# A change to a kernel

A Trainium2 kernel in raw Bass. Each change is traced through the code before it is run; then its result is given, and at the end why.

## The inputs

From the reference program:

~~~python
kernel_name = 'mk_gnn_preln_d2_gnn_r8_570a43'
~~~

The reference program's inputs, by name, type and shape:

~~~text
x: float32 [6250, 160]
src: int32 [100000]
dst: int32 [100000]
edge_attr_16: float32 [100000, 16]
edge_attr_4: float32 [100000, 4]
node_vec1: float32 [6250, 1]
L0_gnn_wm000: float32 [64, 1, 64]
L0_gnn_wm011: float32 [64, 1, 32]
L0_gnn_wm101: float32 [32, 1, 32]
L0_gnn_wm110: float32 [32, 1, 64]
L0_gnn_lm0: float32 [64, 64]
L0_gnn_lm1: float32 [32, 32]
L0_gnn_wu000: float32 [64, 64, 64]
L0_gnn_wu011: float32 [64, 32, 32]
L0_gnn_wu101: float32 [32, 64, 32]
L0_gnn_wu110: float32 [32, 32, 64]
L0_gnn_lu0: float32 [64, 64]
L0_gnn_lu1: float32 [32, 32]
L1_gnn_W_ss: float32 [64, 64]
L1_gnn_W_sv: float32 [64, 32]
L1_gnn_W_vs: float32 [32, 32]
L1_gnn_W_vv: float32 [32, 64]
L1_gnn_W_rad: float32 [160, 16]
L1_gnn_b_rad: float32 [160]
L1_gnn_L_s: float32 [64, 64]
L1_gnn_L_v: float32 [32, 32]
~~~

## The kernel

This version passes the check below. Parts that the changes do not touch are left out, as marked.

~~~python
from contextlib import ExitStack
import concourse.bass as bass
from concourse import mybir
import numpy as np
P = 128
N, E = 6250, 100000
F, S, V = 160, 64, 32
NB = -(-N // P)
NBE = NB + NB % 2
NN = NB * P
EC = -(-E // P)
EN = EC * P
SW = 2 * P
W = (EN + NB * (SW - 1)) // SW
W = -(-W // 20) * 20
Q = -(-W // P)
R0, R1 = 8, 32
# ... lines 18 to 22 left out
A0 = F + 6 * V + F
RH = 3 * V + F
XU = 3 * V + A0
TM = S + 3 * V + 3 * V
TW = TM + 3 * V
# ... lines 28 to 33 stand in the diff
HG = -(-NB // 4)
assert KC * P == A0
WB = 0
# ... lines 37 to 39 left out
WG = WF + 2 * F
W110 = WG + GZ
WC = W110 + 8 * S
WS = WC + V
C_ID, C_TRI, C_ONE, C_IOTA, C_WIN = 0, P, 2 * P, 3 * P, 4 * P
C_PAIR = 4 * P + Q
CW = C_PAIR + S
EPS = 1e-5
def program(nc, xin, rec0, rec1, key0, key1, wsmall, wscale, wbig, const, out):
    f32, i32 = mybir.dt.float32, mybir.dt.int32
    ALU, ACT, AX = mybir.AluOpType, mybir.ActivationFunctionType, mybir.AxisListType
    ds = bass.ds
    ctx = ExitStack()
    with ctx:
        ctx.enter_context(nc.allow_non_contiguous_dma(reason="short tables"))
        def sb(name, shape, dt=f32):
            return ctx.enter_context(nc.sbuf_tensor(name, shape, dt))
        def sem(name):
            return ctx.enter_context(nc.semaphore(name))
        hD = nc.dram_tensor("h_rows", [NN, RH], f32).ap()
# ... lines 60 to 67 stand in the diff
        hS = sb("hS", [P, NB, F])
        RW = (TSLOTS * XU + 2 * P) * 4
        room = sb("room", [P, RW])
        ws = sb("ws", [P, WS])
        cst = sb("cst", [P, CW])
        base = sb("base", [P, W])
        rw0 = sb("rw0", [P, PSLOTS, 4, R0], i32)
        rwz = sb("rwz", [P, 2, 4, RZ])
# ... lines 76 to 82 stand in the diff
        def early(words):
            at[0] += words
            return acc[:, at[0] - words:at[0]]
        keys, blki, blkf, rank, posi = (early(EC) for _ in range(5))
        eq = [early(EC) for _ in range(2)]
# ... lines 88 to 108 stand in the diff
        x0_t, x0_t_sb, c_mm, c_sb = sem("x0_t"), sem("x0_t_sb"), sem("c_mm"), sem("c_sb")
        dv = sem("dv")
        dv_cnt = [sem(f"dv_cnt{l}") for l in range(2)]
        dv_rank = [sem(f"dv_rank{l}") for l in range(2)]
        dv_bn = sem("dv_bn")
        piece = [[sem(f"piece{l}{h}") for h in range(2)] for l in range(2)]
# ... lines 115 to 127 stand in the diff
        wbig_in, u_x_in = sem("wbig_in"), sem("u_x_in")
        agg_c, agg_t, agg_t_sb, agg_mm, agg_sb = sem("agg_c"), sem("agg_t"), sem("agg_t_sb"), sem("agg_mm"), sem("agg_sb")
# ... lines 130 to 142 left out
        xu = room[:, 0:TSLOTS * 4 * XU].rearrange("p (s c f) -> p s c f", s=TSLOTS, c=4)
# ... lines 144 to 180 left out
        sc = late(2 * 4 * F).rearrange("p (s c f) -> p s c f", s=2, c=4)
        mg = late(2 * 4 * F).rearrange("p (s c f) -> p s c f", s=2, c=4)
        gt = late(2 * 4 * F).rearrange("p (s c f) -> p s c f", s=2, c=4)
        mq = late(2 * 4 * 6 * V).rearrange("p (s c f) -> p s c f", s=2, c=4)
        azt = late(2 * 2 * P).rearrange("p (s f) -> p s f", s=2)
        rw1 = late(PSLOTS * 4 * R1).bitcast(i32).rearrange("p (s c r) -> p s c r", s=PSLOTS, c=4)
        def loop(eng, n0, n1):
            return eng.Fori(n0, n1)
# ... lines 189 to 200 left out
        def pair_turns(eng, one):
            for s in range(PSLOTS):
                one(0, s)
            with loop(eng, 1, PTURNS - 1) as it:
                for s in range(PSLOTS):
                    one(it, s)
            for s in range(PSLOTS):
                one(PTURNS - 1, s)
        def at_least(eng, sem, value):
            if not isinstance(value, int) or value > 0:
                eng.wait_ge(sem, value)
# ... lines 212 to 219 left out
        block = ctx.enter_context(nc.Block())
        def store_positions(sp, l, part):
# ... lines 222 to 227 stand in the diff
                if not first:
                    sp.wait_ge(sent[0][h], j * (16 * CH))
                sp.dma_start(spos[:, h, :], posD[0][:, ds(k * CH, CH)]).then_inc(piece[0][h], 16)
                sp.dma_start(srec[:, h, 0:CH * R0], rec0[:, ds(k * (CH * R0), CH * R0)]).then_inc(piece[0][h], 16)
            sp.wait_ge(pos_stored, 16 * (part + 1))
            if part == 0:
                for h in range(2):
                    one(0, h, True)
            with loop(sp, *((1, EARLY // 2), (EARLY // 2, PIECES // 2))[part]) as j:
# ... lines 237 to 273 stand in the diff
                sp.dma_start(tD[ds(b * P, P), :], tS).then_inc(u_t_out, 16)
            def one(b, first):
                if not first:
                    sp.wait_ge(y_done, b)
                sp.dma_start(xb, xin[ds(b * P, P), :]).then_inc(u_x_in, 16)
                if not first:
                    rows(b - 1)
                sp.wait_ge(y_done, b + 1)
                sp.dma_start(x2D[ds(b * P, P), :], y).then_inc(u_x2_out, 16)
            one(0, True)
            with loop(sp, 1, NB) as b:
                one(b, False)
            rows(NB - 1)
        @block.sync
# ... lines 288 to 304 stand in the diff
            store_positions(sp, 0, 1)
            store_tables(0)
            send(sp, 1)
            for part in range(2):
# ... lines 309 to 321 stand in the diff
                sp.dma_start(fx[p], x2D[ds(b * P, P), :]).then_inc(f_x_in[p], 16)
# ... lines 323 to 329 stand in the diff
        @block.gpsimd
        def _(pool):
            def scatter(l, load):
                r = (R0, R1)[l]
                def one(j, h):
                    pool.wait_ge(piece[l][h], (j + 1) * 32)
                    pool.sem_inc(pool_go, 1)
                    for k in range(CH):
                        nc.gpsimd.indirect_dma_start(
                            out=eD[l], out_offset=bass.IndirectOffsetOnAxis(ap=spos[:, h, k:k + 1], axis=0),
                            in_=srec[:, h, k * r:(k + 1) * r], in_offset=None).then_inc(sent[l][h], 16)
                if load:
                    def fetch(j, h, first):
# ... lines 343 to 345 left out
                        pool.dma_start(spos[:, h, :], posD[l][:, ds(k * CH, CH)]).then_inc(piece[l][h], 16)
                        pool.dma_start(srec[:, h, 0:CH * r], rec1[:, ds(k * (CH * r), CH * r)]).then_inc(piece[l][h], 16)
# ... lines 348 to 361 left out
                else:
                    with loop(pool, 0, PIECES // 2) as j:
                        for h in range(2):
                            one(j, h)
            def rows_of(table, dst, idx, done):
                nc.gpsimd.indirect_dma_start(out=dst, out_offset=None, in_=table,
# ... lines 368 to 389 stand in the diff
            pair_turns(pool, gather1)
        @block.vector
        def _(dve):
            v = nc.vector
            class Steps:
                def __init__(self, s, start=0):
                    self.s, self.n, self.start = s, 0, start
                def inc(self, ins):
                    self.n += 1
                    ins.then_inc(self.s, 1)
                def link(self, ins):
# ... lines 401 to 415 stand in the diff
                with loop(dve, 0, NBE) as b:
                    dve.wait_ge(dv_cnt[l], b + 1)
                    v.tensor_scalar(eq[0], blkf, iota[:, ds(b, 1)], 0.0, ALU.is_equal, ALU.add,
                                    accum_out=cnt[:, ds(b, 1)]).then_inc(dv_cnt[l], 1)
                dve.wait_ge(dv_cnt[l], NBE + 1)
                c.inc(v.memset(junk[:, 0:1], 0.0))
                dve.wait_ge(dv, c.n)
# ... lines 423 to 432 stand in the diff
                    per = 4 - part
                    v.tensor_scalar(eq[0][:, 0:m], blkf[:, lo:hi], iota[:, 0:1], None, ALU.is_equal).then_inc(dv_rank[l], 1)
                    with loop(dve, 0, NBE // 2) as j:
                        for h in range(2):
# ... lines 437 to 439 left out
                            v.tensor_tensor_scan(run[h][:, 0:m], ones[:, 0:1].to_broadcast((P, m)), eq[h][:, 0:m],
                                                 off[:, ds(b, 1)], ALU.mult, ALU.add).then_inc(dv_rank[l], 1)
# ... lines 442 to 444 left out
                            v.copy_predicated(rank[:, lo:hi], eq[h][:, 0:m].bitcast(i32), run[h][:, 0:m]).then_inc(dv_rank[l], 1)
                            if part == 0:
                                v.tensor_copy(off[:, ds(b, 1)], run[h][:, m - 1:m]).then_inc(dv_rank[l], 1)
                    steps += per * NBE
# ... lines 449 to 471 stand in the diff
            ranks(0)
            dve.wait_ge(in_ws, 32)
            c.link(v.tensor_tensor(ws[:, :], ws[:, :], scl, ALU.mult))
            dve.wait_ge(in_x, 16)
            with loop(dve, 0, NB) as b:
                v.bn_stats(stats[:, ds(b, 1), :].rearrange("p b s -> p (b s)"),
                           xs[:, ds(b, 1), :].rearrange("p b s -> p (b s)")).then_inc(dv_bn, 1)
# ... lines 479 to 486 left out
            v.tensor_tensor(var, var, tmpn, ALU.add).then_inc(var_ready, 1)
            dve.wait_ge(std_ready, 1)
            c.link(v.reciprocal(rstd, tmpn))
            def over(a):
                return a.rearrange("p (b o) -> p b o", o=1).to_broadcast((P, NB, F))
            c.link(v.tensor_tensor(hS[:, :, :], xs, over(mean), ALU.subtract))
            c.link(v.tensor_tensor(hS[:, :, :], hS[:, :, :], over(rstd), ALU.mult))
# ... lines 494 to 501 stand in the diff
            def rows_in(it, s):
                return (it * (PSLOTS // TSLOTS) + s // TSLOTS + 1) * 64
# ... lines 504 to 540 stand in the diff
            def finish(b, k, first=False):
                po = ps[:, 7, 0:F]
                if k == 0:
                    dve.wait_ge(u_x_in, (b + 1) * 16)
                    v.tensor_tensor(xb, xb, hS[:, ds(b, 1), :].rearrange("p b f -> p (b f)"), ALU.add).then_inc(u_fin, 1)
                elif k == 1:
# ... lines 547 to 551 left out
                    v.scalar_tensor_tensor(y[:, S:F].rearrange("p (w k) -> p k w", k=3),
                                           o1s.rearrange("p (k w) -> p k w", k=3), 1.0 / 64,
                                           po[:, S:F].rearrange("p (w k) -> p k w", k=3), ALU.mult, ALU.add).then_inc(u_fin, 1)
                    dve.wait_ge(u_fin, b * U_FIN + 1)
                    v.tensor_tensor(y[:, 0:S], po[:, 0:S], xb[:, 0:S], ALU.add).then_inc(u_fin, 1)
                elif k == 2:
                    dve.wait_ge(u_fin, b * U_FIN + 3)
                    v.tensor_tensor(y[:, S:F], y[:, S:F], xb[:, S:F], ALU.add).then_inc(y_done, 1)
# ... lines 560 to 567 left out
                elif k == 5:
                    dve.wait_ge(u_fin, b * U_FIN + 7)
                    v.tensor_scalar(mv[:, 2:3], mv[:, 1:2], EPS, None, ALU.add).then_inc(u_var, 1)
            def normalised(b, k):
# ... lines 572 to 574 left out
                elif k == 1:
                    dve.wait_ge(u_norm, b * 2 + 1)
                    v.tensor_scalar(hb, y, mv[:, 0:1], mv[:, 3:4], ALU.subtract, ALU.mult).then_inc(u_norm, 1)
# ... lines 578 to 580 left out
            def node(b, p, first=False):
# ... lines 582 to 607 left out
                def out1(u):
# ... lines 609 to 613 left out
                    v.tensor_tensor(mb.rearrange("p (k j w) -> p k j w", k=3, w=V),
                                    ps[:, u % 2, :].rearrange("p (o j w) -> p o j w", o=1, w=V).to_broadcast((P, 3, 16, V)),
                                    cf.to_broadcast((P, 3, 16, V)), ALU.mult).then_inc(z1_used, 1)
# ... lines 617 to 620 left out
                def behind(part, k):
# ... lines 622 to 664 left out
            dve.wait_ge(tab_in, 96)
# ... lines 666 to 723 stand in the diff
                at_least(dve, f_out[p], i * 16)
                v.tensor_tensor(fo[p], ps[:, 6 + p, 0:F], fx[p], ALU.add).then_inc(f_done, 1)
            def sum_h(b, p):
                at_least(dve, f_t, b - 1)
                v.tensor_tensor(fh[p], acc1[:, ds(b * F, F)], hS[:, ds(b, 1), :].rearrange("p b f -> p (b f)"),
                                ALU.add).then_inc(f_add, 1)
            def next_sum(b, p, i):
                if not (isinstance(b, int) and b == NB - 1):
                    sum_h(b + 1, 1 - p)
            sum_h(0, 0)
            output_pairs(dve, next_sum, total)
# ... lines 735 to 740 stand in the diff
            act.dma_start(keys.bitcast(i32), key1).then_inc(in_key[1], 16)
# ... lines 742 to 745 left out
            for g in range(HG):
# ... lines 747 to 751 left out
                a.activation(hC[:, 4 * g:4 * g + n, :].rearrange("p b (w k) -> p b w k", k=3),
                             ps[:, 3 + g % 2, 0:n * V].rearrange("p (b w o) -> p b w o", b=n, o=1).to_broadcast((P, n, V, 3)),
                             ACT.Copy).then_inc(c_sb, 1)
            act.wait_ge(c_sb, HG)
# ... lines 756 to 766 stand in the diff
                                        scale=rw0[:, s, c, 5:6].bitcast(f32))
                last.then_inc(scaled[0], 1)
            act.wait_ge(tab_in, 48)
            pair_turns(act, dist)
            def copy_sums(b, first=False):
# ... lines 772 to 775 left out
                a.activation(ab, acc[:, ds(b * A0, A0)], ACT.Copy).then_inc(agg_c, 1)
# ... lines 777 to 794 left out
            def copy_h2(b):
# ... lines 796 to 798 left out
                a.activation(hS[:, ds(b, 1), :].rearrange("p b f -> p (b f)"), hb, ACT.Copy).then_inc(h2_kept, 1)
# ... lines 800 to 805 left out
            def node(b, p, first=False):
                last = isinstance(b, int) and b == NB - 1
# ... lines 808 to 836 left out
            def copy_halves(b, first=False):
                act.wait_ge(z0_mm, b * 8 + 8)
# ... lines 839 to 845 stand in the diff
            pairs(act, node)
# ... lines 847 to 880 stand in the diff
                act.wait_ge(f_t, b + 1)
                at_least(act, f_mm, b - 1)
# ... lines 883 to 886 left out
        def _(pe):
            t = nc.tensor
            def flip(dst, src):
                return t.matmul(dst, src, ident, start=True, stop=True)
# ... lines 891 to 900 stand in the diff
                at_least(pe, x0_t_sb, g - 1)
                for b in range(4 * g, min(4 * g + 4, NB)):
                    last = flip(ps[0:S, 1 + g % 2, (b - 4 * g) * P:(b - 4 * g + 1) * P], hS[:, b, 0:S])
                last.then_inc(x0_t, 1)
            def c_rows(g):
                pe.wait_ge(x0_t_sb, g + 1)
                at_least(pe, c_sb, g - 1)
                for k in range(min(4, NB - 4 * g)):
                    last = t.matmul(ps[:, 3 + g % 2, k * V:(k + 1) * V], x0T[g % 2][0:S, k * P:(k + 1) * P], ws[0:S, WC:WC + V],
                                    start=True, stop=True)
                last.then_inc(c_mm, 1)
            x0_flips(0)
            for g in range(HG):
# ... lines 914 to 931 stand in the diff
                for k in range(KC):
                    last = turn(ps[:, 5, k * P:k * P + P], ab[:, k * P:k * P + P])
                last.then_inc(agg_t, 1)
            def aggregate(b):
                pe.wait_ge(agg_t_sb, b + 1)
                for k in range(KC):
                    last = t.matmul(ps[:, 5, 0:F], aT[:, k * P:(k + 1) * P], ws[:, WB + k * F:WB + (k + 1) * F],
                                    start=(k == 0), stop=(k == KC - 1))
                last.then_inc(agg_mm, 1)
# ... lines 941 to 958 left out
            def halves(b):
                pe.wait_ge(u0_c, b + 1)
                t.matmul(ps[:, 7, 0:S], u0s, cst[:, C_PAIR:C_PAIR + S], start=False, stop=True).then_inc(u0_mm, 1)
            def node(b, p, first=False):
                last_block = isinstance(b, int) and b == NB - 1
                def g_turned(half):
# ... lines 965 to 967 left out
                    for c in range(4):
                        for k in (0, 2):
                            last = t.matmul(ps[:, 4, c * P:c * P + P], pz[:, k * 512 + c * P:k * 512 + c * P + P], ident,
                                            start=(k == 0), stop=(k == 2))
                    last.then_inc(g_t, 1)
                def z0_turned(j):
# ... lines 974 to 976 left out
                    for c in range(4):
                        last = turn(ps[:, 2 + j % 2, c * P:c * P + P], pz[:, 512 * (j % 3) + c * P:512 * (j % 3) + c * P + P])
                    last.then_inc(z0_t, 1)
                def z0_product(j):
                    pe.wait_ge(z0_t_sb, b * 8 + j + 1)
                    for c in range(4):
                        m = j * 4 + c
                        h = m % 2 * S
                        last = t.matmul(ps[h:h + S, 4, 0:P], w000[:, m * S:(m + 1) * S], cT[j % 2][:, c * P:c * P + P],
# ... lines 986 to 1039 left out
            pe.wait_ge(t_sb, NB - 1)
            h2_flips(NB - 1)
# ... lines 1042 to 1049 stand in the diff
                                        start=(cc == 0), stop=(cc == 1))
                last.then_inc(summed[1], 1)
# ... lines 1052 to 1065 stand in the diff
                    last = t.matmul(ps[:, 2 * t2 + w, 0:GZ], azt[:, t2, w * P:(w + 1) * P], ws[:, WG:WG + GZ], start=True, stop=True)
                last.then_inc(gate_mm, 1)
# ... lines 1068 to 1081 left out
            pe.wait_ge(gate_done, PAIRS)
# ... lines 1083 to 1093 left out
def place(ws, w000, w011, w101, w110, lm0, lm1, m000, m011, m101, m110, lu0, lu1, ss, sv, vs, vv, rad, bias, ls, lv, one_c=None):
# ... lines 1095 to 1133 left out
def kernel(**inputs):
# ... lines 1135 to 1139 left out
    one = lambda shape, value: _np.full(shape, value, _np.float32)
# ... lines 1141 to 1178 left out
~~~

## The check

Each version is built for the chip and then run in the instruction-level simulator with its race detector on. The run must end, and the outputs must be finite and agree with the reference within bounds. A version can fail by a data race, a semaphore race, a deadlock, NaN or inf, wrong values, a read of memory that it has not written, or a refusal by the build. The simulator fills memory that was never written with NaN and refuses most reads of bytes that still belong to an earlier tile. The race detector takes semaphore waits and drains, with what follows from them, as order. Queue order serves between TensorE's matmuls and transposes, except in the row-tile case below; on another engine it does not order a compute instruction's write after an earlier compute instruction's read, whatever the distance. It also counts as data races, when nothing orders them, two engines on one PSUM bank and 32-partition quadrant, reads included; two matmuls from different row tiles of one tiling mode into one bank and quadrant; and two Pool instructions in which different Q7 cores both read or both write the same 16 partitions, the cores being counted from each operand's start partition. A wait on an engine's compute instruction covers its earlier compute instructions. Most reads of SBUF or PSUM bytes last written under another tensor's name are refused, padding included.

## Change 1, to the kernel above

~~~diff
--- before.py
+++ after.py
@@ -28,6 +28,11 @@
 PSLOTS, TSLOTS = 10, 5
 PAIRS = W // 2
 PTURNS = PAIRS // PSLOTS
+HALF = PSLOTS // 2
+LEAD = 6
+DUM = 20
+FILLS = W * SW // (P * DUM)
+assert FILLS * P * DUM == W * SW and HALF == TSLOTS
 assert PTURNS * PSLOTS == PAIRS and PSLOTS % TSLOTS == 0 and PSLOTS % 2 == 0
 GZ = 2 * F + 2 * S
 KC = A0 // P
@@ -60,8 +65,8 @@
         tD = nc.dram_tensor("t_rows", [NN, TW], f32).ap()
         x2D = nc.dram_tensor("x2_rows", [NN, F], f32).ap()
         posD = [nc.dram_tensor(f"pos{l}", [P, EC], i32).ap() for l in range(2)]
-        eD = [nc.dram_tensor(f"sorted{l}", [EN + SW, r], i32).ap() for l, r in ((0, R0), (1, R1))]
-        tabD = [nc.dram_tensor(f"windows{l}", [2, Q * P], i32).ap() for l in range(2)]
+        eD = [nc.dram_tensor(f"sorted{l}", [W * SW, r], i32).ap() for l, r in ((0, R0), (1, R1))]
+        tabD = [nc.dram_tensor(f"windows{l}", [1, Q * P], i32).ap() for l in range(2)]
         baseD = [nc.dram_tensor(f"bases{l}", [1, Q * P], f32).ap() for l in range(2)]
         acc = sb("acc", [P, NB * A0])
         acc1 = acc[:, 0:NB * F]
@@ -76,7 +81,7 @@
         srec = sb("srec", [P, 2, CH * R1], i32)
         spos = sb("spos", [P, 2, CH], i32)
         keyp = sb("keyp", [P, TSLOTS, 4])
-        tab = sb("tab", [P, 2 * W], i32)
+        tab = sb("tab", [P, LEAD + W], i32)
         ps = ctx.enter_context(nc.psum_tensor("ps", [P, 8, 512], f32))
         ident, tri, ones, iota = (cst[:, c:c + P] for c in (C_ID, C_TRI, C_ONE, C_IOTA))
         at = [0]
@@ -88,21 +93,21 @@
         run = [early(EC) for _ in range(2)]
         scl = early(WS)
         xs = early(NB * F).rearrange("p (b f) -> p b f", f=F)
-        tail = early(2 * R1).bitcast(i32)
+        dummy = [early(DUM * r).bitcast(i32) for r in (R0, R1)]
         hC = early(NB * 3 * V).rearrange("p (b f) -> p b f", f=3 * V)
         x0T = [early(4 * P) for _ in range(2)]
-        cnt, off, tot, incl, exc, nwin, nwi, wend, pad, mask, junk = (early(NBE) for _ in range(11))
+        cnt, off, tot, exc, nwin, nwi, wend, mask, junk = (early(NBE) for _ in range(9))
         stats = early(NB * 6).rearrange("p (b s) -> p b s", s=6)
         mean, var, tmpn, rstd = (early(NB) for _ in range(4))
-        wb_, wst, wpad, wbase = (early(Q) for _ in range(4))
-        wsti, wbi = (early(Q).bitcast(i32) for _ in range(2))
+        wb_, wbase = (early(Q) for _ in range(2))
+        wbi = early(Q).bitcast(i32)
         assert at[0] <= NB * A0
         in_key = [sem(f"in_key{l}") for l in range(2)]
         in_x, in_c, in_ws = sem("in_x"), sem("in_c"), sem("in_ws")
         cnt_ready, off_ready = sem("cnt_ready"), sem("off_ready")
         pos_ready, pos_stored = sem("pos_ready"), sem("pos_stored")
         tabs_ready, tabs_stored = sem("tabs_ready"), sem("tabs_stored")
-        tail_ready, tail_stored = sem("tail_ready"), sem("tail_stored")
+        dummy_ready, filled = sem("dummy_ready"), [sem(f"filled{l}") for l in range(2)]
         var_ready, std_ready = sem("var_ready"), sem("std_ready")
         h_ready, h_stored = sem("h_ready"), sem("h_stored")
         acc_clear = sem("acc_clear")
@@ -115,13 +120,14 @@
         sent = [[sem(f"sent{l}{h}") for h in range(2)] for l in range(2)]
         tab_in = sem("tab_in")
         pool_go = sem("pool_go")
-        rec_in = [[sem(f"rec_in{l}{s}") for s in range(PSLOTS)] for l in range(2)]
+        rec_in = [[sem(f"rec_in{l}{h}") for h in range(2)] for l in range(2)]
         row_in = [[sem(f"row_in{l}{s}") for s in range(TSLOTS)] for l in range(2)]
         key_done = [sem(f"key_done{l}") for l in range(2)]
         scaled = [sem(f"scaled{l}") for l in range(2)]
         built = [sem(f"built{l}") for l in range(2)]
         summed = [sem(f"summed{l}") for l in range(2)]
         added = [sem(f"added{l}") for l in range(2)]
+        added_first = [sem(f"added_first{l}") for l in range(2)]
         attr_in, attr_t, attr_c, gate_mm, gate_done = sem("attr_in"), sem("attr_t"), sem("attr_c"), sem("gate_mm"), sem("gate_done")
         rwz_clear = sem("rwz_clear")
         e_mul, z_sum, v_add, s_add, msg = sem("e_mul"), sem("z_sum"), sem("v_add"), sem("s_add"), sem("msg")
@@ -222,6 +228,11 @@
             lo, hi = ((0, EARLY * CH), (EARLY * CH, EC))[part]
             sp.wait_ge(pos_ready, 2 * l + part + 1)
             sp.dma_start(posD[l][:, lo:hi], posi[:, lo:hi].bitcast(i32)).then_inc(pos_stored, 16)
+        def fill(eng, l):
+            eng.wait_ge(dummy_ready, l + 1)
+            r = (R0, R1)[l]
+            eng.dma_start(eD[l].rearrange("(p n m) r -> p n (m r)", p=P, m=DUM),
+                          dummy[l].rearrange("p (o f) -> p o f", o=1).to_broadcast((P, FILLS, DUM * r))).then_inc(filled[l], 16)
         def send(sp, part):
             def one(j, h, first):
                 k = j * 2 + h
@@ -237,37 +248,25 @@
                 for h in range(2):
                     one(j, h, False)
         def load_tables(sp, l):
-            sp.wait_ge(tabs_stored, 48 * (l + 1))
+            sp.wait_ge(tabs_stored, 32 * (l + 1))
             if l == 1:
-                sp.wait_ge(added[0], W)
-            sp.dma_start(tab[0:1, 0:W], tabD[l][0:1, 0:W]).then_inc(tab_in, 16)
-            sp.dma_start(tab[0:1, W:2 * W], tabD[l][1:2, 0:W]).then_inc(tab_in, 16)
+                sp.wait_ge(added[0], PAIRS)
+            sp.dma_start(tab[0:1, 0:LEAD], tabD[l][0:1, 0:LEAD]).then_inc(tab_in, 16)
+            sp.dma_start(tab[0:1, LEAD:LEAD + W], tabD[l][0:1, 0:W]).then_inc(tab_in, 16)
             sp.dma_start(base[:, :], baseD[l][0:1, 0:W].to_broadcast((P, W))).then_inc(tab_in, 16)
-            sp.wait_ge(tab_in, 48 * (l + 1))
-            sp.wait_ge(tail_stored, 32)
             for h in range(2):
                 sp.wait_ge(sent[l][h], 16 * CH * (PIECES // 2))
-        def windows0(sp):
-            def one(it, s):
-                q = it * PSLOTS + s
-                for w in range(2):
-                    start = sp.value_load(tab[0:1, ds(q * 2 + w, 1)], min_val=0, max_val=EN)
-                    if w == 0:
-                        at_least(sp, summed[0], q - PSLOTS + 1)
-                    sp.dma_start(rw0[:, s, 2 * w:2 * w + 2, :].rearrange("p c r -> p (c r)"),
-                                 eD[0][ds(start, SW), :].rearrange("(p c) r -> p (c r)", c=2)).then_inc(rec_in[0][s], 16)
-            pair_turns(sp, one)
-        def windows1(sp):
-            def one(it, s):
-                q = it * PSLOTS + s
-                for w in range(2):
-                    start = sp.value_load(tab[0:1, ds(q * 2 + w, 1)], min_val=0, max_val=EN)
-                    if w == 0:
-                        at_least(sp, scaled[1], q - PSLOTS + 1)
-                        at_least(sp, e_mul, q - PSLOTS + 1)
-                    sp.dma_start(rw1[:, s, 2 * w:2 * w + 2, :].rearrange("p c r -> p (c r)"),
-                                 eD[1][ds(start, SW), :].rearrange("(p c) r -> p (c r)", c=2)).then_inc(rec_in[1][s], 16)
-            pair_turns(sp, one)
+        def records(sp, l, rw, used):
+            def one(it, h):
+                at_least(sp, used, it * PSLOTS + (h - 1) * HALF)
+                sp.dma_start(rw[:, h * HALF:(h + 1) * HALF, :, :].rearrange("p s (w c) r -> p (s w) (c r)", w=2),
+                             eD[l][ds((it * 2 + h) * (HALF * 2 * SW), HALF * 2 * SW), :].rearrange("(q p c) r -> p q (c r)", p=P, c=2)
+                             ).then_inc(rec_in[l][h], 16)
+            for h in range(2):
+                one(0, h)
+            with loop(sp, 1, PTURNS) as it:
+                for h in range(2):
+                    one(it, h)
         def nodes_io(sp):
             def rows(b):
                 sp.wait_ge(t_sb, b + 1)
@@ -288,17 +287,13 @@
         def _(sp):
             sp.dma_start(keys.bitcast(i32), key0).then_inc(in_key[0], 16)
             sp.dma_start(cst[:, :], const).then_inc(in_c, 16)
+            fill(sp, 0)
             sp.dma_start(xs, xin.rearrange("(b p) f -> p b f", p=P)).then_inc(in_x, 16)
             sp.dma_start(ws[:, :], wsmall).then_inc(in_ws, 16)
             sp.dma_start(scl, wscale).then_inc(in_ws, 16)
-            sp.wait_ge(tail_ready, 3)
-            for l, r in ((0, R0), (1, R1)):
-                sp.dma_start(eD[l][EN:EN + SW, :].rearrange("(p c) r -> p (c r)", c=2),
-                             tail[:, 0:2 * r]).then_inc(tail_stored, 16)
             def store_tables(l):
                 sp.wait_ge(tabs_ready, l + 1)
-                sp.dma_start(tabD[l][0, :].rearrange("(q p) -> p q", p=P), wsti).then_inc(tabs_stored, 16)
-                sp.dma_start(tabD[l][1, :].rearrange("(q p) -> p q", p=P), wbi).then_inc(tabs_stored, 16)
+                sp.dma_start(tabD[l][0, :].rearrange("(q p) -> p q", p=P), wbi).then_inc(tabs_stored, 16)
                 sp.dma_start(baseD[l][0, :].rearrange("(q p) -> p q", p=P), wbase).then_inc(tabs_stored, 16)
             store_positions(sp, 0, 0)
             send(sp, 0)
@@ -309,13 +304,13 @@
                 store_positions(sp, 1, part)
             store_tables(1)
             load_tables(sp, 0)
-            windows0(sp)
+            records(sp, 0, rw0, summed[0])
             sp.wait_ge(summed[0], PAIRS)
             sp.dma_start(room[:, 0:S * S // 2 + V * V], wbig).then_inc(wbig_in, 16)
             nodes_io(sp)
             sp.wait_ge(u_t_out, 16 * NB)
             load_tables(sp, 1)
-            windows1(sp)
+            records(sp, 1, rw1, v_add)
             sp.wait_ge(u_x2_out, 16 * NB)
             def load(b, p, i):
                 at_least(sp, f_done, b - 1)
@@ -323,7 +318,7 @@
             def store(b, p, i):
                 sp.wait_ge(f_done, b + 1)
                 sp.dma_start(out[ds(b * P, P), :], fo[p]).then_inc(f_out[p], 16)
-            sp.wait_ge(added[1], W)
+            sp.wait_ge(added[1], PAIRS)
             output_pairs(sp, load, store)
             sp.wait_ge(f_out[0], 16 * (NB - NB // 2))
             sp.wait_ge(f_out[1], 16 * (NB // 2))
@@ -368,22 +363,25 @@
                                              in_offset=bass.IndirectOffsetOnAxis(ap=idx, axis=0)).then_inc(done, 16)
             def gather0(it, s):
                 q = it * PSLOTS + s
-                pool.wait_ge(rec_in[0][s], (it + 1) * 32)
+                if s % HALF == 0:
+                    pool.wait_ge(rec_in[0][s // HALF], (it + 1) * 16)
                 at_least(pool, summed[0], q - TSLOTS + 1)
                 pool.sem_inc(pool_go, 1)
                 for c in range(4):
                     rows_of(hD, xu[:, s % TSLOTS, c, 0:RH], rw0[:, s, c, 0:1], row_in[0][s % TSLOTS])
             def gather1(it, s):
                 q = it * PSLOTS + s
-                pool.wait_ge(rec_in[1][s], (it + 1) * 32)
-                at_least(pool, e_mul, q - TSLOTS + 1)
-                at_least(pool, scaled[1], q - TSLOTS + 1)
+                if s % HALF == 0:
+                    pool.wait_ge(rec_in[1][s // HALF], (it + 1) * 16)
+                at_least(pool, v_add, q - TSLOTS + 1)
                 pool.sem_inc(pool_go, 1)
                 for c in range(4):
                     rows_of(tD, tb[:, s % TSLOTS, c, :], rw1[:, s, c, 0:1], row_in[1][s % TSLOTS])
+            pool.wait_ge(filled[0], 16)
             scatter(0, False)
             pool.wait_ge(h_stored, 48)
             pair_turns(pool, gather0)
+            pool.wait_ge(filled[1], 16)
             scatter(1, True)
             pool.wait_ge(u_t_out, 16 * NB)
             pool.wait_ge(u_x2_out, 16 * NB)
@@ -401,15 +399,14 @@
                     self.inc(ins)
                     dve.wait_ge(self.s, self.start + self.n)
             c = Steps(dv)
-            c.inc(v.memset(tail, 0))
-            dve.wait_ge(dv, 1)
-            for k in (1, R0 + 1, R1 + 1):
-                v.memset(tail[:, k:k + 1], 2 * NN).then_inc(tail_ready, 1)
+            for l, r in ((0, R0), (1, R1)):
+                c.link(v.memset(dummy[l], 0))
+                v.memset(dummy[l].rearrange("p (m r) -> p m r", r=r)[:, :, 1:2], 2 * NN).then_inc(dummy_ready, 1)
             def ranks(l):
                 dve.wait_ge(in_key[l], 16)
                 if l:
                     dve.wait_ge(pos_stored, 32)
-                    dve.wait_ge(tabs_stored, 48)
+                    dve.wait_ge(tabs_stored, 32)
                 c.link(v.tensor_scalar(blki.bitcast(i32), keys.bitcast(i32), 7, None, ALU.arith_shift_right))
                 c.link(v.tensor_copy(blkf, blki.bitcast(i32)))
                 v.memset(junk[:, 2:3], 0.0).then_inc(dv_cnt[l], 1)
@@ -423,10 +420,14 @@
                 v.memset(junk[:, 0:1], 0.0).then_inc(cnt_ready, 1)
                 dve.wait_ge(off_ready, l + 1)
                 c.link(v.tensor_copy(tot, ps[:, 0, 64:64 + NBE]))
-                c.link(v.tensor_tensor_scan(incl, ones[:, 0:NBE], tot, 0.0, ALU.mult, ALU.add))
-                c.link(v.tensor_tensor(exc, incl, tot, ALU.subtract))
+                c.link(v.tensor_scalar(nwin, tot, float(SW - 1), None, ALU.add))
+                c.link(v.tensor_copy(nwi.bitcast(i32), nwin))
+                c.link(v.tensor_scalar(nwi.bitcast(i32), nwi.bitcast(i32), SW.bit_length() - 1, None, ALU.arith_shift_right))
+                c.link(v.tensor_copy(nwin, nwi.bitcast(i32)))
+                c.link(v.tensor_tensor_scan(wend, ones[:, 0:NBE], nwin, 0.0, ALU.mult, ALU.add))
+                c.link(v.tensor_tensor(exc, wend, nwin, ALU.subtract))
+                c.link(v.tensor_scalar(exc, exc, float(SW), -1.0, ALU.mult, ALU.add))
                 c.link(v.tensor_tensor(off, exc, ps[:, 0, 0:NBE], ALU.add))
-                c.link(v.tensor_scalar(off, off, -1.0, None, ALU.add))
                 steps = 1
                 for part, (lo, hi) in enumerate(((0, EARLY * CH), (EARLY * CH, EC))):
                     m = hi - lo
@@ -449,23 +450,12 @@
                     dve.wait_ge(dv_rank[l], steps)
                     steps += 1
                     v.tensor_copy(posi[:, lo:hi].bitcast(i32), rank[:, lo:hi]).then_inc(pos_ready, 1)
-                c.link(v.tensor_scalar(nwin, tot, float(SW - 1), None, ALU.add))
-                c.link(v.tensor_copy(nwi.bitcast(i32), nwin))
-                c.link(v.tensor_scalar(nwi.bitcast(i32), nwi.bitcast(i32), SW.bit_length() - 1, None, ALU.arith_shift_right))
-                c.link(v.tensor_copy(nwin, nwi.bitcast(i32)))
-                c.link(v.tensor_tensor_scan(wend, ones[:, 0:NBE], nwin, 0.0, ALU.mult, ALU.add))
-                c.link(v.scalar_tensor_tensor(pad, nwin, float(SW), tot, ALU.mult, ALU.subtract))
                 for q in range(Q):
                     i = cst[:, C_WIN + q:C_WIN + q + 1]
                     c.link(v.tensor_scalar(mask[:, 0:NB], wend[:, 0:NB], i, None, ALU.is_le))
                     c.link(v.tensor_reduce(wb_[:, q:q + 1], mask[:, 0:NB], AX.X, ALU.add))
-                    c.link(v.tensor_tensor(mask[:, 0:NB], mask[:, 0:NB], pad[:, 0:NB], ALU.mult))
-                    c.link(v.tensor_reduce(wpad[:, q:q + 1], mask[:, 0:NB], AX.X, ALU.add))
-                c.link(v.scalar_tensor_tensor(wst, cst[:, C_WIN:C_WIN + Q], float(SW), wpad, ALU.mult, ALU.subtract))
-                c.link(v.tensor_scalar(wst, wst, float(EN), None, ALU.min))
                 c.link(v.tensor_scalar(wb_, wb_, float(NB - 1), None, ALU.min))
                 c.link(v.tensor_scalar(wbase, wb_, -float(P), None, ALU.mult))
-                c.link(v.tensor_copy(wsti, wst))
                 c.link(v.tensor_copy(wbi, wb_))
                 v.memset(junk[:, 1:2], 0.0).then_inc(tabs_ready, 1)
             dve.wait_ge(in_c, 16)
@@ -494,8 +484,9 @@
             v.tensor_scalar(hS[:, :, :], hS[:, :, :], 0.0, None, ALU.max).then_inc(h_ready, 1)
             ranks(1)
             dve.wait_ge(pos_stored, 64)
-            dve.wait_ge(tabs_stored, 96)
-            dve.wait_ge(tail_stored, 32)
+            dve.wait_ge(tabs_stored, 64)
+            dve.wait_ge(filled[0], 16)
+            dve.wait_ge(filled[1], 16)
             dve.wait_ge(h_stored, 48)
             c.link(v.memset(acc[:, :], 0.0))
             dve.wait_ge(tab_in, 48)
@@ -504,37 +495,41 @@
             def one_hot(dst, key, n):
                 return v.tensor_tensor(dst, iota.rearrange("p (o f) -> p o f", o=1).to_broadcast((P, n, P)),
                                        key.rearrange("p (c o) -> p c o", o=1).to_broadcast((P, n, P)), ALU.is_equal)
-            def block_of(w):
-                return dve.value_load(tab[0:1, ds(w + W, 1)], min_val=0, max_val=NB - 1)
-            def products(it, s, behind):
+            def blocks_of(pair, n):
+                _, numbers = nc.values_load_multi_w_load_instructions(
+                    tab[0:1, ds(pair * 2 + LEAD, 2 * n)], engines=(mybir.EngineType.DVE,), min_val=0, max_val=NB - 1,
+                    skip_runtime_bounds_check_because="the table's numbers are clamped to NB - 1 where they are made")
+                return numbers
+            def add0(q, s, w, block):
+                if w == 0:
+                    dve.wait_ge(summed[0], q + 1)
+                    at_least(dve, added[0], q)
+                else:
+                    dve.wait_ge(added_first[0], q + 1)
+                a = acc[:, ds(block * A0, A0)]
+                v.tensor_tensor(a, a, ps[:, 2 * (s % 2) + w, :], ALU.add).then_inc((added_first, added)[w][0], 1)
+            numbers0 = [None] * HALF
+            def edges0(it, s):
                 q, t5 = it * PSLOTS + s, s % TSLOTS
+                behind = not (isinstance(it, int) and it == 0 and s == 0)
+                if s % HALF == 0:
+                    v10 = blocks_of(q - 1, HALF)
+                    numbers0[:] = [v10[2 * k:2 * k + 2] for k in range(HALF)]
                 dve.wait_ge(row_in[0][t5], rows_in(it, s))
                 rr = rw0[:, s, :, 2:5].bitcast(f32).rearrange("p c (o k) -> p c o k", o=1).to_broadcast((P, 4, 2 * V, 3))
                 v.tensor_tensor(xu[:, t5, :, RH:RH + 6 * V].rearrange("p c (g k) -> p c g k", k=3),
-                                xu[:, t5, :, 0:6 * V].rearrange("p c (g k) -> p c g k", k=3), rr, ALU.mult).then_inc(built[0], 1)
-                blocks = []
+                                xu[:, t5, :, 0:6 * V].rearrange("p c (g k) -> p c g k", k=3), rr, ALU.mult)
                 if behind:
-                    blocks.append(block_of(q * 2 - 2))
-                dve.wait_ge(key_done[0], (q + 1) * 2)
-                at_least(dve, summed[0], q - 1)
+                    add0(q - 1, s - 1, 0, numbers0[t5][0])
+                dve.wait_ge(key_done[0], q + 1)
                 one_hot(oh[:, s % 2, :, :], keyp[:, t5, :], 4).then_inc(built[0], 1)
                 if behind:
-                    blocks.append(block_of(q * 2 - 1))
-                return blocks
-            def add0(q, s, blocks):
-                dve.wait_ge(summed[0], q + 1)
-                for w in range(2):
-                    a = acc[:, ds(blocks[w] * A0, A0)]
-                    at_least(dve, added[0], q * 2 + w)
-                    v.tensor_tensor(a, a, ps[:, 2 * (s % 2) + w, :], ALU.add).then_inc(added[0], 1)
-            def edges0(it, s):
-                behind = not (isinstance(it, int) and it == 0 and s == 0)
-                blocks = products(it, s, behind)
-                if behind:
-                    add0(it * PSLOTS + s - 1, s - 1, blocks)
+                    add0(q - 1, s - 1, 1, numbers0[t5][1])
             pair_turns(dve, edges0)
-            add0(PAIRS - 1, PSLOTS - 1, [block_of(W - 2), block_of(W - 1)])
-            dve.wait_ge(added[0], W)
+            last_two = blocks_of(PAIRS - 1, 1)
+            for w in range(2):
+                add0(PAIRS - 1, PSLOTS - 1, w, last_two[w])
+            dve.wait_ge(added[0], PAIRS)
             dve.wait_ge(wbig_in, 16)
             v.tensor_scalar(w000, w000, 5120.0 ** -0.5, None, ALU.mult).then_inc(w000_scaled, 1)
             U_DVE, U_FIN = 5, 7
@@ -666,58 +661,64 @@
             dve.wait_ge(h2_kept, NB)
             v.memset(rwz[:, :, :, :], 0.0).then_inc(rwz_clear, 1)
             c.link(v.memset(acc1, 0.0))
-            def front(it, s, behind):
+            def add1(q, s, w, block):
+                if w == 0:
+                    dve.wait_ge(summed[1], q + 1)
+                    at_least(dve, added[1], q)
+                else:
+                    dve.wait_ge(added_first[1], q + 1)
+                a = acc1[:, ds(block * F, F)]
+                v.tensor_tensor(a, a, ps[:, 4 + s % 2, w * F:w * F + F], ALU.add).then_inc((added_first, added)[w][1], 1)
+            def vectors(q, s):
+                t2 = s % 2
+                dve.wait_ge(scaled[1], q + 1)
+                v.tensor_tensor(mg[:, t2, :, S:F], mq[:, t2, :, 0:3 * V], sc[:, t2, :, S:F], ALU.add).then_inc(v_add, 1)
+            def scalars(q, s):
+                t2 = s % 2
+                dve.wait_ge(gate_done, q + 1)
+                v.tensor_tensor(mg[:, t2, :, 0:S].rearrange("p (w c) u -> p w c u", w=2),
+                                ps[:, 2 * t2:2 * t2 + 2, 2 * F:GZ].rearrange("p w (c u) -> p w c u", c=2),
+                                sc[:, t2, :, 0:S].rearrange("p (w c) u -> p w c u", w=2), ALU.add).then_inc(s_add, 1)
+            def messages(q, s):
+                dve.wait_ge(s_add, q + 1)
+                v.tensor_tensor(mg[:, s % 2, :, :], mg[:, s % 2, :, :], gt[:, s % 2, :, :], ALU.mult).then_inc(msg, 1)
+            numbers1 = [None] * HALF
+            def edges1(it, s):
                 q, t2, t5 = it * PSLOTS + s, s % 2, s % TSLOTS
+                start = isinstance(it, int) and it == 0
+                if s % HALF == 0:
+                    v10 = blocks_of(q - 3, HALF)
+                    numbers1[:] = [v10[2 * k:2 * k + 2] for k in range(HALF)]
                 ev = rw1[:, s, :, 3:6].bitcast(f32).rearrange("p c (o d) -> p c o d", o=1).to_broadcast((P, 4, 2 * V, 3))
                 dve.wait_ge(row_in[1][t5], rows_in(it, s))
                 at_least(dve, v_add, q - 1)
-                at_least(dve, z_sum, q - 1)
                 v.tensor_tensor(mq[:, t2, :, :].rearrange("p c (v d) -> p c v d", d=3),
                                 tb[:, t5, :, F:TW].rearrange("p c (v d) -> p c v d", d=3), ev, ALU.mult).then_inc(e_mul, 1)
-                blocks = []
-                if behind:
-                    blocks.append(block_of(q * 2 - 6))
-                dve.wait_ge(key_done[1], (q + 1) * 2)
+                dve.wait_ge(key_done[1], q + 1)
                 at_least(dve, summed[1], q - TSLOTS + 1)
                 one_hot(oh1[:, t5, :, :], keyp[:, t5, :], 4).then_inc(built[1], 1)
-                if behind:
-                    blocks.append(block_of(q * 2 - 5))
                 dve.wait_ge(e_mul, q + 1)
                 at_least(dve, attr_t, q - 1)
                 v.tensor_reduce(rwz[:, t2, :, R1:RZ], mq[:, t2, :, 3 * V:6 * V].rearrange("p c (v d) -> p c v d", d=3),
                                 AX.X, ALU.add).then_inc(z_sum, 1)
-                return blocks
-            def gated(q, s):
-                t2 = s % 2
-                dve.wait_ge(scaled[1], q + 1)
-                at_least(dve, summed[1], q - 1)
-                v.tensor_tensor(mg[:, t2, :, S:F], mq[:, t2, :, 0:3 * V], sc[:, t2, :, S:F], ALU.add).then_inc(v_add, 1)
-                dve.wait_ge(gate_done, q + 1)
-                v.tensor_tensor(mg[:, t2, :, 0:S].rearrange("p (w c) u -> p w c u", w=2),
-                                ps[:, 2 * t2:2 * t2 + 2, 2 * F:GZ].rearrange("p w (c u) -> p w c u", c=2),
-                                sc[:, t2, :, 0:S].rearrange("p (w c) u -> p w c u", w=2), ALU.add).then_inc(s_add, 1)
-                dve.wait_ge(v_add, q + 1)
-                dve.wait_ge(s_add, q + 1)
-                v.tensor_tensor(mg[:, t2, :, :], mg[:, t2, :, :], gt[:, t2, :, :], ALU.mult).then_inc(msg, 1)
-            def add1(q, s, blocks):
-                dve.wait_ge(summed[1], q + 1)
+                if not (start and s < 3):
+                    add1(q - 3, s - 3, 0, numbers1[t5][0])
+                if not (start and s < 1):
+                    vectors(q - 1, s - 1)
+                    scalars(q - 1, s - 1)
+                if not (start and s < 3):
+                    add1(q - 3, s - 3, 1, numbers1[t5][1])
+                if not (start and s < 1):
+                    messages(q - 1, s - 1)
+            pair_turns(dve, edges1)
+            vectors(PAIRS - 1, PSLOTS - 1)
+            scalars(PAIRS - 1, PSLOTS - 1)
+            messages(PAIRS - 1, PSLOTS - 1)
+            last_six = blocks_of(PAIRS - 3, 3)
+            for k in (3, 2, 1):
                 for w in range(2):
-                    a = acc1[:, ds(blocks[w] * F, F)]
-                    at_least(dve, added[1], q * 2 + w)
-                    v.tensor_tensor(a, a, ps[:, 4 + s % 2, w * F:w * F + F], ALU.add).then_inc(added[1], 1)
-            def edges1(it, s):
-                q = it * PSLOTS + s
-                start = isinstance(it, int) and it == 0
-                blocks = front(it, s, not (start and s < 3))
-                if not (start and s < 1):
-                    gated(q - 1, s - 1)
-                if not (start and s < 3):
-                    add1(q - 3, s - 3, blocks)
-            pair_turns(dve, edges1)
-            gated(PAIRS - 1, PSLOTS - 1)
-            for k in (3, 2, 1):
-                add1(PAIRS - k, PSLOTS - k, [block_of(W - 2 * k), block_of(W - 2 * k + 1)])
-            dve.wait_ge(added[1], W)
+                    add1(PAIRS - k, PSLOTS - k, w, last_six[2 * (3 - k) + w])
+            dve.wait_ge(added[1], PAIRS)
             def total(b, p, i):
                 dve.wait_ge(f_mm, b + 1)
                 dve.wait_ge(f_x_in[p], i * 16 + 16)
@@ -735,6 +736,7 @@
         @block.scalar
         def _(act):
             a = nc.scalar
+            fill(act, 1)
             act.wait_ge(var_ready, 1)
             a.activation(tmpn, var, ACT.Sqrt).then_inc(std_ready, 1)
             act.wait_ge(pos_ready, 1)
@@ -756,11 +758,13 @@
             act.dma_start(rows[:, :, 0:3 * V], hC).then_inc(h_stored, 16)
             def dist(it, s):
                 q, t5 = it * PSLOTS + s, s % TSLOTS
-                act.wait_ge(rec_in[0][s], (it + 1) * 32)
-                at_least(act, built[0], 2 * (q - TSLOTS + 1))
+                if s % HALF == 0:
+                    act.wait_ge(rec_in[0][s // HALF], (it + 1) * 16)
+                at_least(act, built[0], q - TSLOTS + 1)
                 for w in range(2):
-                    a.activation(keyp[:, t5, 2 * w:2 * w + 2], rw0[:, s, 2 * w:2 * w + 2, 1:2].rearrange("p c o -> p (c o)"),
-                                 ACT.Identity, bias=base[:, ds(q * 2 + w, 1)]).then_inc(key_done[0], 1)
+                    last = a.activation(keyp[:, t5, 2 * w:2 * w + 2], rw0[:, s, 2 * w:2 * w + 2, 1:2].rearrange("p c o -> p (c o)"),
+                                        ACT.Identity, bias=base[:, ds(q * 2 + w, 1)])
+                last.then_inc(key_done[0], 1)
                 act.wait_ge(row_in[0][t5], (it * (PSLOTS // TSLOTS) + s // TSLOTS + 1) * 64)
                 for c in range(4):
                     last = a.activation(xu[:, t5, c, RH + 6 * V:XU], xu[:, t5, c, 3 * V:RH], ACT.Copy,
@@ -839,7 +843,7 @@
                 if not first:
                     act.wait_ge(u0_mm, b)
                 a.activation(u0s, ps[:, 4, 0:P], ACT.Copy).then_inc(u0_c, 1)
-            act.wait_ge(added[0], W)
+            act.wait_ge(added[0], PAIRS)
             copy_sums(0, True)
             copy_aggregates(0, 0, True)
             copy_factors(0, 0)
@@ -847,34 +851,42 @@
             std(NB - 1)
             copy_h2(NB - 1)
             copy_rows(NB - 1)
-            def scales(it, s):
+            def attributes(it, s):
                 q, t2, t5 = it * PSLOTS + s, s % 2, s % TSLOTS
-                act.wait_ge(rec_in[1][s], (it + 1) * 32)
+                if s % HALF == 0:
+                    act.wait_ge(rec_in[1][s // HALF], (it + 1) * 16)
                 at_least(act, attr_t, q - 1)
                 a.activation(rwz[:, t2, :, 6:23], rw1[:, s, :, 6:23].bitcast(f32), ACT.Copy).then_inc(attr_in, 1)
                 at_least(act, built[1], q - TSLOTS + 1)
                 for w in range(2):
-                    a.activation(keyp[:, t5, 2 * w:2 * w + 2], rw1[:, s, 2 * w:2 * w + 2, 1:2].rearrange("p c o -> p (c o)"),
-                                 ACT.Identity, bias=base[:, ds(q * 2 + w, 1)]).then_inc(key_done[1], 1)
+                    last = a.activation(keyp[:, t5, 2 * w:2 * w + 2], rw1[:, s, 2 * w:2 * w + 2, 1:2].rearrange("p c o -> p (c o)"),
+                                        ACT.Identity, bias=base[:, ds(q * 2 + w, 1)])
+                last.then_inc(key_done[1], 1)
+            def scales(it, s):
+                q, t2, t5 = it * PSLOTS + s, s % 2, s % TSLOTS
                 act.wait_ge(row_in[1][t5], (it * (PSLOTS // TSLOTS) + s // TSLOTS + 1) * 64)
                 at_least(act, s_add, q - 1)
-                at_least(act, v_add, q - 1)
                 for c in range(4):
                     last = a.activation(sc[:, t2, c, :], tb[:, t5, c, 0:F], ACT.Copy, scale=rw1[:, s, c, 2:3].bitcast(f32))
                 last.then_inc(scaled[1], 1)
             def edges1(it, s):
                 q, t2 = it * PSLOTS + s, s % 2
+                more = not (isinstance(it, int) and it == PTURNS - 1 and s == PSLOTS - 1)
+                ahead = it + (s + 1) // PSLOTS, (s + 1) % PSLOTS
                 act.wait_ge(attr_t, q + 1)
                 at_least(act, gate_mm, q - 1)
                 a.activation(azt[:, t2, :], ps[:, 6 + t2, 0:2 * P], ACT.Copy).then_inc(attr_c, 1)
-                if not (isinstance(it, int) and it == PTURNS - 1 and s == PSLOTS - 1):
-                    scales(it + (s + 1) // PSLOTS, (s + 1) % PSLOTS)
+                if more:
+                    attributes(*ahead)
                 act.wait_ge(gate_mm, q + 1)
                 at_least(act, msg, q - 1)
                 a.activation(gt[:, t2, :, :].rearrange("p (w c) f -> p w (c f)", w=2), ps[:, 2 * t2:2 * t2 + 2, 0:2 * F],
                              ACT.Sigmoid).then_inc(gate_done, 1)
+                if more:
+                    scales(*ahead)
             act.wait_ge(tab_in, 96)
             act.wait_ge(rwz_clear, 1)
+            attributes(0, 0)
             scales(0, 0)
             pair_turns(act, edges1)
             def sum_t(b, p, i):
@@ -891,10 +903,11 @@
             def turn(dst, src):
                 return t.transpose(dst, src, ident)
             pe.wait_ge(in_c, 16)
-            for l in range(2):
+            def offsets(l):
                 pe.wait_ge(cnt_ready, l + 1)
                 t.matmul(ps[:, 0, 0:NBE], tri, cnt, start=True, stop=True)
                 t.matmul(ps[:, 0, 64:64 + NBE], ones, cnt, start=True, stop=True).then_inc(off_ready, 1)
+            offsets(0)
             pe.wait_ge(h_ready, 1)
             pe.wait_ge(in_ws, 32)
             def x0_flips(g):
@@ -914,18 +927,19 @@
                 if g + 1 < HG:
                     x0_flips(g + 1)
                 c_rows(g)
+            offsets(1)
             def sums(it, s):
                 q, t5 = it * PSLOTS + s, s % TSLOTS
-                pe.wait_ge(built[0], (q + 1) * 2)
+                pe.wait_ge(built[0], q + 1)
                 pe.wait_ge(scaled[0], q + 1)
-                at_least(pe, added[0], q * 2 - 2)
+                at_least(pe, added[0], q - 1)
                 for w in range(2):
                     for cc in range(2):
                         last = t.matmul(ps[:, 2 * (s % 2) + w, :], oh[:, s % 2, 2 * w + cc, :], xu[:, t5, 2 * w + cc, 3 * V:XU],
                                         start=(cc == 0), stop=(cc == 1))
                 last.then_inc(summed[0], 1)
             pair_turns(pe, sums)
-            pe.wait_ge(added[0], W)
+            pe.wait_ge(added[0], PAIRS)
             pe.wait_ge(wbig_in, 16)
             def sums_t(b):
                 pe.wait_ge(agg_c, b + 1)
@@ -1042,8 +1056,7 @@
             rows(NB - 1)
             def sums1(q, s):
                 pe.wait_ge(msg, q + 1)
-                pe.wait_ge(built[1], q + 1)
-                at_least(pe, added[1], q * 2 - 2)
+                at_least(pe, added[1], q - 1)
                 for w in range(2):
                     for cc in range(2):
                         last = t.matmul(ps[:, 4 + s % 2, w * F:w * F + F], oh1[:, s % TSLOTS, 2 * w + cc, :], mg[:, s % 2, 2 * w + cc, :],
@@ -1052,14 +1065,14 @@
             def edges1(it, s):
                 q, t2 = it * PSLOTS + s, s % 2
                 start = isinstance(it, int) and it == 0
+                if not (start and s < 2):
+                    sums1(q - 2, s - 2)
                 pe.wait_ge(z_sum, q + 1)
                 pe.wait_ge(attr_in, q + 1)
                 at_least(pe, attr_c, q - 1)
                 for w in range(2):
                     last = flip(ps[:, 6 + t2, w * P:(w + 1) * P], rwz[:, t2, 2 * w:2 * w + 2, :].rearrange("p c r -> p (c r)"))
                 last.then_inc(attr_t, 1)
-                if not (start and s < 2):
-                    sums1(q - 2, s - 2)
                 pe.wait_ge(attr_c, q + 1)
                 at_least(pe, s_add, q - 1)
                 for w in range(2):
~~~

### Trace

1. Hunks in order.
 - Constants: HALF=5, LEAD=6, DUM=20, FILLS.
 - `eD` becomes W*SW rows, `tabD` one row, `tab` [P, LEAD+W].
 - `tail` becomes `dummy`; several early buffers go.
 - `rec_in` is per half; `added_first`, `dummy_ready`, `filled` are new.
 - `fill` and `records` replace the tail rows and `windows0/1`; `load_tables` loses waits.
 - Pool: gathers wait per half; gather1 waits `v_add`; scatters wait `filled`.
 - DVE: padded offsets in `ranks`; waits before clearing `acc`; edges0 interleaved; edges1 split into vectors, scalars, messages, add1.
 - ACT: `fill(act, 1)`, one `key_done` per pair, `attributes` split from `scales`.
 - PE: `offsets(1)` moved later, `sums` counts changed, `sums1` moved to the front of edges1.

2. Constants. EC=782, EN=100096. W=(100096+49*255)//256=439, rounded up to 440. PAIRS=220, PTURNS=22, FILLS=112640/2560=44, and the assert holds. Padded windows: even with 50 blocks, (100096+50*255)//256=440, so positions stay inside 112640 rows.

3. Offsets. `nwin` is (tot+255)>>8, `wend` its running sum, and `exc` is (wend-nwin)*256-1. Adding the triangular count gives the old offset with blocks rounded up to whole windows. `wb_` counts `wend <= i`, which gives the window's block. Each step is a `c.link`, so each is waited for.

4. Does the fill race with the scatter? `pool.wait_ge(filled[0], 16)` and `filled[1]` precede the scatters, and the record loads wait for `sent`, so all follow the fill. `dummy` lies in `acc`; DVE waits for both `filled` before `memset(acc[:, :], 0.0)`. The dummy key 12544 minus at most 6144 is outside 0..127, index 0 is a valid row, and the other fields are zero, so no NaN arises.
 Early space grows by 800-64-100-12=624 words. WS rests on left-out lines, so the total cannot be formed.

5. `tab`. `blocks_of(q - 1, 5)` at q=0 reads columns 4..13; at q=215, 434..443; the last pair, 444..445. edges1 at q=0 reads 0..9; `last_six` reads 440..445. All are within 446 and loaded. The reload for l=1 waits `added[0]` = 220, after DVE's last load. Readers wait `tab_in` 48 and 96, full counts.
 `tabs_stored` 32 cannot be met by the second pair of stores: `tabs_ready` 2 follows DVE's own wait for 32.

6. `records`. Half (it,h) is 10 windows, 2560 rows, from (it*2+h)*2560; the destination is [P,10,2r], matching shapes. For it=1, h=0 the wait is `used` 5 (pairs 0..4); h=1 waits 10. For l=0, `summed` implies keys, scaling, multiply and gather. For l=1, `v_add` of a pair follows `scaled`, hence the earlier ACT reads, and follows DVE's `e_mul` in program order. Each reuse is closed.

7. edges0. The one-hot lost its `summed[0]` wait. `add0(q - 1, s - 1, 0, ...)` directly before it waits `summed[0] >= q`, stronger than q-1. `sums(q)` waits `added[0] >= q-1`, so banks 2*(q%2)+w are free; the opposite two banks are being added. At s=0, (-1)%2=1 selects the right banks. w=1 waits `added_first`, w=0 waits the previous `added`, so equal blocks are ordered. The xu multiply has no increment, but the later `built[0]` covers it.

8. `offsets(1)` writes bank 0 after `cnt_ready` 2, which follows DVE's reads of bank 0 in `ranks(0)`. x0 flips use banks 1 and 2 and c_rows 3 and 4, so none collides.

9. edges1 deadlock check at a middle q. DVE needs `scaled[1]` q and `gate_done` q. ACT gives these from its edges1(q-2) and (q-1). PE gives `gate_mm` q in edges1(q-1) after `sums1(q-3)`, which needs messages(q-3), done in DVE edges1(q-2). `gather1(q)` needs `v_add` q-4. No cycle is seen.

10. edges1 removed waits. mq: `v_add >= q-1` covers the earlier reduce as well. sc: `s_add >= q-1` follows vectors of the same pair. sums1 without `built[1]`: `msg` follows the one-hot on DVE. messages without its `v_add` wait: `s_add` is incremented after vectors. These close.

11. The old `gated` also had `at_least(dve, summed[1], q - 1)`. It protected `mg[:, t2]`: `sums1(q-2)` on PE reads that slot and vectors(q) writes columns S:F of it. Is the order still given? In edges1(q'), vectors(q'-1) comes after `add1(q - 3, s - 3, 0, ...)`, which waits `summed[1] >= q'-2`. The need is (q'-1)-1=q'-2. For q'=3, add1(0) waits 1 and vectors(2) needs 1. For q'=219, add1(216) waits 217 and vectors(218) needs 217. Inside the turns this closes.

12. The tail: `vectors(PAIRS - 1, PSLOTS - 1)` runs directly after `pair_turns(dve, edges1)`. It is pair 219, slot 1, the slot read by `sums1(217)`. The need is `summed[1] >= 218`. The only wait in the call is `dve.wait_ge(scaled[1], q + 1)`, 220. add1 of pair 217, which would wait 218, comes after messages(219).

13. Could `scaled[1]` 220 carry the order? `scales` for pair 219 runs in ACT's edges1(218). Its chain waits `attr_t` 219, `gate_mm` 219, `msg` 217, `s_add` 218 and `row_in`. On PE, `attr_t` 219 and `gate_mm` 219 come from edges1(218), whose front is `sums1(216)`. `sums1(217)` stands at the front of PE edges1(219), after all of those. Pool's gather of 219 waits only `v_add` 215.

14. Could DVE's earlier waits carry it? In edges1(219) it waits `summed[1]` 215 and 217, `attr_t` 218, `gate_done` 219 and `added[1]`. `gate_done` 219 rests on `gate_mm` 219, again PE edges1(218). PE increments after `sums1(217)` in its edges1(219) are `summed[1]` 218, `attr_t` 220 and `gate_mm` 220. DVE meets the last through `gate_done` 220 only in scalars(219), after the vectors write. No wait orders PE's read of `mg[:, 1, :, S:F]` before that write.

15. Queue order does not help: DVE and PE are different engines, and the Trainium skill's overview says engines run independently and synchronize only through semaphores. PE may finish in time in practice, but nothing enforces it.

16. Weighing. Everything up to the tail of the second edge pass closes. The fault is the last vectors call: DVE writes slot 1 of `mg` while PE's `sums1(217)` read of it is unordered. The missing order exists on every schedule, so the race detector should report it; wrong values would need unlucky timing. The forecast is a data race.

Verdict before the run: it fails with a data race (chance of passing: 6 in 100).

### Result

The version failed with a data race.

~~~text
RaceCondition: Single-core race (core 0)
WRITE(acc) without proper synchronization with prior op READ(acc) which is PE instruction #8068, but this WRITE is only synchronized with PE instructions through #8067.
Prior Instruction I-8014 :  PE Matmult wait:S[added1]>=216 out=[dt.float32@ps_set+2560:[[4096, 128], [1, 160]]] in=[dt.float32@acc_set+19360:[[25088, 128], [1, 160]], dt.float32@acc_set+15904:[[25088, 128], [1, 128]]] start_tensor_calc=True stop_tensor_calc=False tile_size=(128, 128) tile_position=(0, 0) 
Current Instruction I-4574 : DVE TensorTensor wait:S[scaled1]>=220 out=[dt.float32@acc_set+19424:[[25088, 128], [160, 4], [1, 96]]] in=[dt.float32@acc_set+22048:[[25088, 128], [192, 4], [1, 96]], dt.float32@acc_set+18144:[[25088, 128], [160, 4], [1, 96]]] op=AluOpType.add  update:S[v_add]++1
~~~

## Trying a fix

Step 12 found it: `sums1(217)` is I-8014 with its wait `added1>=216`. It reads slot 1 of `mg` from 19360. I-4574 is the tail's vectors write for pair 219, at 19424 = 19360 + S, behind only `scaled1>=220`. The dropped `summed[1]` wait of `gated` must return there.

~~~diff
--- before.py
+++ after.py
@@ -712,4 +712,5 @@
                     messages(q - 1, s - 1)
             pair_turns(dve, edges1)
+            dve.wait_ge(summed[1], PAIRS - 2)
             vectors(PAIRS - 1, PSLOTS - 1)
             scalars(PAIRS - 1, PSLOTS - 1)
~~~

`summed[1]` 218 comes from the last matmul of `sums1(217)`, so the slot is read before the write. That call needs `msg` 218 and `added[1]` 216, both given by DVE before the tail, so no deadlock arises. Within the turns, the w=0 add already waits for the needed count. The remaining risk is a race in the output part that the first one hid. Chance of passing: 90 in 100.

The patched version passed the check.

The run confirms, for the checker, that the added wait closes the reported race without a deadlock or a hidden fault; the patched version was not run on a chip. It cures the fault: the last `vectors` call now follows PE's read of that `mg` slot. The rest of the change stays. The printed code shows no other place to mend.

## Why change 1 failed

The deciding rule: a write on one engine must be ordered after another engine's earlier read of the same bytes, by a wait, or a chain of waits, that is met only once that read is done. The Trainium skill's overview calls unsynchronized concurrent access to the same memory a real hazard, so a chip could corrupt pair 217's sums; not run. In the starting kernel `gated` carried `at_least(dve, summed[1], q - 1)` before every such write, the last pair's included.

The trace in hindsight. The forecast was right. Steps 12 to 14 decided it: the tail call, its lone wait, and the chain that stops at PE's `edges1(218)`. The patched version settles for the checker the doubts of steps 4 to 10, since the patch leaves those lines alone: the fill, the table columns, `records`, the edges0 interleaving, the bank use and the removed waits. Step 4 left the early-space total open because it rests on left-out lines; the build accepted it. No second fault was named.

To carry over. When a loop body drops a wait because a neighbouring call makes the same wait, check the calls unrolled after the loop for that neighbour's place. Here the last `vectors` came before the `add1` that should have covered it.
